# A change to a kernel

A Trainium2 kernel in raw Bass. Each change is traced through the code before it is run; then its result is given, and at the end why.

## The inputs

The reference program's inputs, by name, type and shape:

~~~text
x: float32 [16, 256, 512]
ctx_512: float32 [16, 256, 256]
fside_BxSxS_0: float32 [16, 256, 256]
L0_xattn_a_ln1_g: float32 [512]
L0_xattn_a_ln1_b: float32 [512]
L0_xattn_a_ln2_g: float32 [256]
L0_xattn_a_ln2_b: float32 [256]
L0_xattn_a_Wq: float32 [512, 512]
L0_xattn_a_bq: float32 [512]
L0_xattn_a_Wk: float32 [256, 512]
L0_xattn_a_bk: float32 [512]
L0_xattn_a_Wv: float32 [256, 512]
L0_xattn_a_bv: float32 [512]
L0_xattn_a_Wo: float32 [512, 512]
L0_xattn_a_bo: float32 [512]
L0_xattn_v_ln1_g: float32 [512]
L0_xattn_v_ln1_b: float32 [512]
L0_xattn_v_ln2_g: float32 [256]
L0_xattn_v_ln2_b: float32 [256]
L0_xattn_v_Wq: float32 [512, 512]
L0_xattn_v_bq: float32 [512]
L0_xattn_v_Wk: float32 [256, 512]
L0_xattn_v_bk: float32 [512]
L0_xattn_v_Wv: float32 [256, 512]
L0_xattn_v_bv: float32 [512]
L0_xattn_v_Wo: float32 [512, 512]
L0_xattn_v_bo: float32 [512]
L0_xattn_ln_g: float32 [512]
L0_xattn_ln_b: float32 [512]
L0_xattn_fc_W: float32 [512, 512]
L0_xattn_fc_b: float32 [512]
~~~

## The kernel

This version passes the check below. Parts that the changes do not touch are left out, as marked.

~~~python
from contextlib import ExitStack
import concourse.bass as bass
from concourse import mybir
F32 = mybir.dt.float32
F32R = mybir.dt.float32r
ALU = mybir.AluOpType
ACT = mybir.ActivationFunctionType
AX_X = mybir.AxisListType.X
P = 128
EPS = 1e-5
MODS = ("a", "v")
VECTORS = [((m, n), f"L0_xattn_{MODS[m]}_{n}") for m in (0, 1) for n in ("ln1_g", "ln2_g", "ln2_b", "bq", "bk", "bv")]
VECTORS += [(n, f"L0_xattn_{n}") for n in ("ln_g", "ln_b")]
def build(nc, a):
    B, S, D = a["x"].shape
    D2 = a["ctx_512"].shape[2]
    E = a["L0_xattn_a_Wq"].shape[1]
    DC, EC, D2C = D // P, E // P, D2 // P
    T = S // P
    TILES = 2 * T
    PAIRS = B // 2
    ROWS = TILES * P
    SCALE = float(E) ** -0.5
# ... lines 24 to 28 left out
    def par(m, name):
        return a[f"L0_xattn_{MODS[m]}_{name}"]
    ctx = ExitStack()
    with ctx:
        def sb(name, shape, dt=F32, stack=ctx):
            return stack.enter_context(nc.sbuf_tensor(name, shape, dt))
        def sem(name):
            return ctx.enter_context(nc.semaphore(name))
        prod = [ctx.enter_context(nc.psum_tensor(f"prod{k}", [P, 512], F32)) for k in range(4)]
        turn = [ctx.enter_context(nc.psum_tensor(f"turn{k}", [P, 512], F32)) for k in range(4)]
# ... lines 39 to 50 left out
        u_col = sb("u_col", [P, 2, D2C])
        w_row = sb("w_row", [P, 2, D])
        r0 = sb("r0", [P, TILES, 2])
        r0_scratch = sb("r0_scratch", [P, 2, D2C + EC])
        one_128th = sb("one_128th", [P, 1])
        minus_half = sb("minus_half", [P, TILES])
# ... lines 57 to 77 left out
        x_res = sb("x_res", [P, TILES, D])
        z1 = sb("z1", [P, TILES, D])
        z2 = sb("z2", [P, 2, TILES, D2])
        probs = sb("probs", [P, 2, 2, T, S])
        y = sb("y", [P, TILES, D])
        yn = sb("yn", [P, 2, D])
        first = ExitStack()
        WqT = [sb(f"WqT{m}", [P, EC, D], stack=first) for m in (0, 1)]
        w_diag = sb("w_diag", [P, 2, DC, P], stack=first)
        vec_rows = sb("vec_rows", [64, P], stack=first)
        w_scratch = sb("w_scratch", [P, D2 + 1], stack=first)
        norm_rows = sb("norm_rows", [P, 2, 2 * D + 2 * D2 + 1], stack=first)
        M_scaled = sb("M_scaled", [P, 2, DC, D2], stack=first)
        WkT = [sb(f"WkT{m}", [P, EC, D2 + 1], stack=first) for m in (0, 1)]
        first.close()
        z2r_hi = sb("z2r_hi", [P, 2, TILES, D2], F32R)
        z2r_lo = sb("z2r_lo", [P, 2, TILES, D2], F32R)
        z1T_hi = sb("z1T_hi", [P, DC, ROWS], F32R)
        z1T_lo = sb("z1T_lo", [P, DC, ROWS], F32R)
        z2T_hi = sb("z2T_hi", [P, 2, D2C, ROWS], F32R)
        z2T_lo = sb("z2T_lo", [P, 2, D2C, ROWS], F32R)
        tT_hi = sb("tT_hi", [P, 2, D2C, ROWS], F32R)
        tT_lo = sb("tT_lo", [P, 2, D2C, ROWS], F32R)
        second = ExitStack()
        bo_v = sb("bo_v", [P, D], stack=second)
        b2_rows = sb("b2_rows", [P, 2, D2], stack=second)
        scratch = sb("scratch", [P, D2], stack=second)
        fcW_b = sb("fcW_b", [P, DC, D], stack=second)
        Wo = [sb(f"Wo{m}", [P, EC, D], stack=second) for m in (0, 1)]
        second.close()
        WvT = [x_res[:, 2 * m:2 * m + 2, :].rearrange("p n d -> p (n d)").rearrange("p (c e) -> p c e", c=EC)
               for m in (0, 1)]
        fcW = y
        WA_scaled_sb = yn
        WqT_b1 = probs[:].rearrange("p b m t s -> p (b m t s)").rearrange("p (c e) -> p c e", c=EC)
        cT_hi = sb("cT_hi", [P, 2, 2, D2C, S], F32R)
        cT_lo = sb("cT_lo", [P, 2, 2, D2C, S], F32R)
        share_hi = sb("share_hi", [P, 4, 512], F32R)
        share_lo = sb("share_lo", [P, 4, 512], F32R)
        vec_at, NVEC = {}, 0
        for key, name in VECTORS:
            vec_at[key] = (NVEC, a[name].shape[0] // P)
            NVEC += vec_at[key][1]
        def vec_cols(key):
            at, c = vec_at[key]
            return vec[:, at:at + c]
        def col(kind, m, k0=0, k1=4):
            at = (kind * 2 + m) * 4
            return cols[:, at + k0:at + k1]
        r0_cols = cols[:, 32:34]
        u_b2 = cols[:, 34:36]
        G1S, BQ, W, BV = range(4)
        b1_row, g1_row = [[norm_rows[:, m, k * D:(k + 1) * D] for m in (0, 1)] for k in (0, 1)]
        g2_row = [norm_rows[:, m, 2 * D:2 * D + D2] for m in (0, 1)]
        b2_one_row = [norm_rows[:, m, 2 * D + D2:2 * D + 2 * D2 + 1] for m in (0, 1)]
        ld = {k: sem(k + "_loaded") for k in ("vec", "WqT1", "WkT0", "WkT1", "WvT0", "WvT1", "Wo0", "Wo1", "b2_rows", "fc_b",
                                              "fcW", "norm_rows0", "norm_rows1", "rows")}
        ld["WqT0"] = [sem("WqT0_left_loaded"), sem("WqT0_right_loaded")]
# ... lines 136 to 141 left out
        g1s_ready = sem("g1s_ready")
        products = sem("products")
        sums = sem("sums")
        bq_cols = sem("bq_cols")
        w_dots = sem("w_dots")
        diag_ready = sem("diag_ready")
        r0_parts = sem("r0_parts")
        r0_full = sem("r0_full")
        r0_ready = sem("r0_ready")
# ... lines 151 to 156 left out
        M_full = sem("M_full")
# ... lines 158 to 161 left out
        u_full = sem("u_full")
        u_ready = sem("u_ready")
# ... lines 164 to 188 left out
        zc_full, zc_hi, zc_lo = sem("zc_full"), sem("zc_hi"), sem("zc_lo")
# ... lines 190 to 214 left out
        def wait(eng, s, pair, per, n):
            v = pair * per + n
            if not isinstance(v, int) or v > 0:
                eng.wait_ge(s, v)
        def passes(hi_l, lo_l, hi_r, lo_r):
            return ((hi_l, hi_r), (hi_l, lo_r), (lo_l, hi_r))
        def steps(program):
            def run(eng):
                program(-1, False, True, True)
                program(0, True, True, True)
                with eng.Fori(1, PAIRS - 2) as i:
                    program(i, True, True, True)
                program(PAIRS - 2, True, True, False)
                program(PAIRS - 1, True, False, False)
            return run
        block = ctx.enter_context(nc.Block())
        @block.sync
        def _(sp):
            def load_x(p):
                for b in (0, 1):
                    sp.dma_start(x_in[:, b * T:(b + 1) * T, :].rearrange("p t d -> p (t d)"),
                                 x_rows[p, :, b, :]).then_inc(x_loaded, 16)
            def load_ctx(p, m):
                sp.dma_start(z2[:, m, :, :].rearrange("p (b t) d -> p b (t d)", b=2),
                             ctx_rows[m][p, :, :, :]).then_inc(ctx_loaded[m], 16)
            def load_res(p):
                for b in (0, 1):
                    sp.dma_start(x_res[:, b * T:(b + 1) * T, :].rearrange("p t d -> p (t d)"),
                                 x_rows[p, :, b, :]).then_inc(res_loaded, 16)
            def weight(dst, src, s):
                sp.dma_start(dst[:], src.rearrange("(c p) n -> p c n", p=P)).then_inc(s, 16)
            def row(dst, src, s):
                sp.dma_start(dst, src[None, :].to_broadcast([P, src.shape[0]])).then_inc(s, 16)
            sp.dma_start(vec_rows[0:NVEC, :], a["vectors"]).then_inc(ld["vec"], 16)
            weight(WkT[0], a["WkT0"], ld["WkT0"])
# ... lines 250 to 272 left out
            def body(i, back, front, norms):
                X, Y, Z = i, i + 1, i + 2
# ... lines 275 to 308 left out
        def _(pe):
            def mm(out, l, r, start, stop):
                return nc.tensor.matmul(out, l, r, start=start, stop=stop)
# ... lines 312 to 314 left out
            for m in (0, 1):
                pe.wait_ge(ld[f"WkT{m}"], 16)
                for j in range(DC):
                    k = m * DC + j
                    if j % 2 == 0 and j // 2 < len(ld[f"WqT{m}"]):
                        pe.wait_ge(ld[f"WqT{m}"][j // 2], 16)
                    if k >= 4:
                        pe.wait_ge(M_scaled_done, k - 3)
                        pe.wait_ge(w_dots, k - 3)
                    for e in range(EC):
                        last = mm(prod[k % 4][:, 0:D2 + 1], WqT[m][:, e, j * P:(j + 1) * P], WkT[m][:, e, :],
                                  e == 0, e == EC - 1)
                    last.then_inc(M_full, 1)
            pe.wait_ge(vec_ready, 1)
            pe.wait_ge(ones_ready, 1)
            def key_term(m):
                pe.wait_ge(M_scaled_done, DC + 3 + m)
                pe.wait_ge(w_dots, DC + 3 + m)
                pe.wait_ge(bq_cols, m + 1)
                for j in range(D2C):
                    for e in range(EC):
                        last = mm(prod[2 + m][:, j:j + 1], WkT[m][:, e, j * P:(j + 1) * P], col(BQ, m, e, e + 1),
                                  e == 0, e == EC - 1)
                last.then_inc(u_full, 1)
            for m in (0, 1):
                pe.wait_ge(diag_ready, m + 1)
# ... lines 341 to 343 left out
                if m == 0:
                    key_term(0)
            def row_terms():
                pe.wait_ge(r0_parts, 6)
                mm(prod[3][:, D2C:D2C + 2], ones[:], r0_cols, True, True).then_inc(r0_full, 1)
            def output_weights():
                for m in (0, 1):
                    pe.wait_ge(ld[f"WvT{m}"], 16)
                    pe.wait_ge(ld[f"Wo{m}"], 16)
                    for j in range(D2C):
                        k = m * D2C + j
                        wait(pe, zc_lo, 0, 4, k + 1)
                        for e in range(EC):
                            last = mm(turn[k][:], WvT[m][:, e, j * P:(j + 1) * P], Wo[m][:, e, :], e == 0, e == EC - 1)
                        last.then_inc(WA_full, 1)
            def constant_rows():
                wait(pe, exp_done, 0, 8, 2)
                pe.wait_ge(row_sums, 2 * EC)
                mm(prod[0][:], ones[:], c_row[:], True, True).then_inc(rows_full, 1)
                wait(pe, exp_done, 0, 8, 4)
                pe.wait_ge(f_parts, 2)
                mm(prod[1][:], ones[:], f_row[:], True, False)
                mm(prod[1][:], ones[:], fcW_b[:, 0, :], False, False)
                mm(prod[1][:], ones[:], fcW_b[:, 1, :], False, True).then_inc(rows_full, 1)
            def body(i, back, front, norms):
                X, Y = i, i + 1
                def turn_z1(k):
                    if k == 0 and back:
                        wait(pe, z1_ready, Y, 4, 4)
                    if not back and k >= 2:
                        pe.wait_ge(w_ready, k - 1)
                    wait(pe, pt_lo, X, 4, k + 1)
                    for n in range(TILES):
                        if k == 0 and not back:
                            pe.wait_ge(z1_ready, n + 1)
                        last = nc.tensor.transpose(turn[k][:, n * P:(n + 1) * P], z1[:, n, k * P:(k + 1) * P], ident[:])
                    last.then_inc(zx_full, 1)
                def context(k):
                    b, m = divmod(k, 2)
                    wait(pe, pt_lo, X, 4, k + 1)
                    wait(pe, out_ready, X - 1, 4, k + 1)
                    if isinstance(i, int) and i == 0 and k < 2:
                        pe.wait_ge(rows_ready, k + 1)
                    if b == 0:
                        wait(pe, z2r_lo_done, X, 2, m + 1)
                    for j in range(D2C):
                        for kt in range(T):
                            l = (z2r_hi[:, m, b * T + kt, j * P:(j + 1) * P], z2r_lo[:, m, b * T + kt, j * P:(j + 1) * P])
                            r = (share_hi[:, k, kt * S:(kt + 1) * S], share_lo[:, k, kt * S:(kt + 1) * S])
                            for q, (ll, rr) in enumerate(passes(*l, *r)):
                                last = mm(prod[k][:, j * S:(j + 1) * S], ll, rr, kt == 0 and q == 0,
                                          kt == T - 1 and q == 2)
                    last.then_inc(c_full, 1)
                def project(k):
                    m, j = divmod(k, D2C)
                    if back:
                        wait(pe, c_lo, X, 4, k + 1)
                    elif k < 2:
                        pe.wait_ge(M_lo_done[0], DC)
                    else:
                        pe.wait_ge(M_lo_done[1], DC)
                        pe.wait_ge(u_ready, 2)
                        pe.wait_ge(r0_ready, 1)
                    for c in range(DC):
                        if k == 0:
                            wait(pe, zx_lo, Y, 4, c + 1)
                        l = (M_hi[:, m, c, j * P:(j + 1) * P], M_lo[:, m, c, j * P:(j + 1) * P])
                        for q, (ll, rr) in enumerate(passes(*l, z1T_hi[:, c, :], z1T_lo[:, c, :])):
                            last = mm(prod[k][:], ll, rr, c == 0 and q == 0, c == DC - 1 and q == 2)
                    last.then_inc(t_full, 1)
                def turn_z2(k):
                    m, j = divmod(k, D2C)
                    wait(pe, z2_ready, Y, 8, 4 * m + 4)
                    wait(pe, zx_lo, Y, 4, k + 1)
                    for n in range(TILES):
                        last = nc.tensor.transpose(turn[k][:, n * P:(n + 1) * P], z2[:, m, n, j * P:(j + 1) * P], ident[:])
                    last.then_inc(zc_full, 1)
                def output(n):
# ... lines 422 to 428 left out
                    for m in (0, 1):
                        for j in range(D2C):
                            l = (cT_hi[:, b, m, j, t * P:(t + 1) * P], cT_lo[:, b, m, j, t * P:(t + 1) * P])
                            for q, (ll, rr) in enumerate(passes(*l, WA_hi[:, m, j, :], WA_lo[:, m, j, :])):
                                last = mm(prod[n][:], ll, rr, (m, j, q) == (0, 0, 0), (m, j, q) == (1, D2C - 1, 2))
                    last.then_inc(f_full, 1)
                def scores(k):
# ... lines 436 to 450 left out
                def turn_y(n):
                    wait(pe, yn_ready, X, 4, n + 1)
                    if front:
                        wait(pe, zc_lo, Y, 4, n + 1)
                    for c in range(DC):
                        last = nc.tensor.transpose(turn[n][:, c * P:(c + 1) * P], yn[:, n % 2, c * P:(c + 1) * P], ident[:])
                    last.then_inc(yt_full, 1)
                def linear(n):
                    wait(pe, yt_lo, X, 4, n + 1)
                    if front:
                        wait(pe, exp_done, Y, 8, 2 * n + 2)
                    for c in range(DC):
                        l = (share_hi[:, n, c * P:(c + 1) * P], share_lo[:, n, c * P:(c + 1) * P])
                        for q, (ll, rr) in enumerate(passes(*l, fc_hi[:, c, :], fc_lo[:, c, :])):
                            last = mm(prod[n][:], ll, rr, c == 0 and q == 0, c == DC - 1 and q == 2)
                    last.then_inc(h_full, 1)
                def turn_probs(k):
# ... lines 468 to 471 left out
                    else:
                        pe.wait_ge(WA_scaled, k + 1)
                        pe.wait_ge(row_sums, 2 * EC)
                    for kt in range(T):
                        for t in range(T):
                            last = nc.tensor.transpose(turn[k][:, kt * S + t * P:kt * S + (t + 1) * P],
                                                       probs[:, b, m, t, kt * P:(kt + 1) * P], ident[:])
                    last.then_inc(pt_full, 1)
                for k in range(4):
                    if front:
                        turn_z1(k)
                    if back:
                        context(k)
                if not back:
                    key_term(1)
                if front:
                    for k in range(4):
                        project(k)
                        turn_z2(k)
                        if not back and k == 0:
                            row_terms()
                for n in range(4):
                    if back:
                        output(n)
                        if n >= 2:
                            turn_y(n - 2)
                if not front:
                    linear(0)
                for k in range(4):
                    if front:
                        scores(k)
                    if back and k in (1, 2):
                        turn_y(k + 1)
                if not back:
                    output_weights()
                for n in range(4):
# ... lines 508 to 514 left out
                if front:
                    turn_probs(3)
                if not back:
                    constant_rows()
            steps(body)(pe)
        @block.scalar
        def _(act):
            def hi(out, in_, **kw):
                return nc.scalar.activation(out, in_, ACT.Identity if "bias" in kw else ACT.Copy, **kw)
            def hi_M(m, j):
                act.wait_ge(M_scaled_done, m * DC + j + 1)
                hi(M_hi[:, m, j, :], M_scaled[:, m, j, :]).then_inc(M_hi_done, 1)
            def sum_products(m):
                act.wait_ge(products, m + 1)
                for e in range(EC):
                    nc.scalar.activation(WqT_b1[:, e, :], WqT_b1[:, e, :], ACT.Copy,
                                         accum_out=col(BQ, m, e, e + 1)).then_inc(sums, 1)
            def diagonals(m):
                for j in range(DC):
                    act.wait_ge(w_dots, m * DC + j + 1)
                    last = hi(w_diag[:, m, j, :], ident[:], scale=col(W, m, j, j + 1))
                last.then_inc(diag_ready, 1)
            act.wait_ge(ident_ready, 1)
            hi_M(0, 0)
            hi_M(0, 1)
            sum_products(0)
            hi_M(0, 2)
            hi_M(0, 3)
            diagonals(0)
            for j in range(DC):
                hi_M(1, j)
            diagonals(1)
            sum_products(1)
            def hi_fc():
                act.wait_ge(ld["fcW"], 16)
                for c in range(DC):
                    hi(fc_hi[:, c, :], fcW[:, c, :], scale=vec_cols("ln_g")[:, c:c + 1]).then_inc(fc_hi_done, 1)
            def hi_WA():
                for m in (0, 1):
                    for j in range(D2C):
                        k = m * D2C + j
                        act.wait_ge(WA_full, k + 1)
                        if k >= 2:
                            act.wait_ge(WA_lo_done, k - 1)
                        hi(WA_scaled_sb[:, k % 2, :], turn[k][:],
                           scale=vec_cols((m, "ln2_g"))[:, j:j + 1]).then_inc(WA_scaled, 1)
                        act.wait_ge(WA_scaled, k + 1)
                        hi(WA_hi[:, m, j, :], WA_scaled_sb[:, k % 2, :]).then_inc(WA_hi_done, 1)
            def rows_c_f():
                for k, row in enumerate((c_row, f_row)):
                    act.wait_ge(rows_full, k + 1)
                    nc.scalar.activation(row[:], prod[k][:], ACT.Copy).then_inc(rows_ready, 1)
            def body(i, back, front, norms):
                X, Y = i, i + 1
                def sum_product(k):
                    n, m = divmod(k, 2)
                    slot = probs[:, k % 4 // 2, k % 2, :, :].rearrange("p t s -> p (t s)")
                    wait(act, r_product, Y, 8, k + 1)
                    nc.scalar.activation(slot, slot, ACT.Copy, accum_out=r_sum[:, n, m:m + 1]).then_inc(r_summed, 1)
                def hi_y(n):
                    wait(act, yt_full, X, 4, n + 1)
                    hi(share_hi[:, n, :], turn[n][:]).then_inc(yt_hi, 1)
                def exp(k):
                    b, m = divmod(k, 2)
                    wait(act, bias_ready, Y, 4, k + 1)
                    for t in range(T):
                        nc.scalar.activation(probs[:, b, m, t, :], prod[k][:, t * S:(t + 1) * S], ACT.Exp,
                                             bias=exp_bias[:, b, m, t:t + 1],
                                             accum_out=exp_sum[:, b, m, t:t + 1]).then_inc(exp_done, 1)
                def normalise(k):
                    b, m = divmod(k, 2)
                    wait(act, inv_ready, Y, 4, k + 1)
                    for t in range(T):
                        nc.scalar.activation(probs[:, b, m, t, :], probs[:, b, m, t, :], ACT.Copy,
                                             scale=exp_inv[:, b, m, t:t + 1]).then_inc(probs_ready, 1)
                for k in range(4):
                    if front:
                        wait(act, zx_full, Y, 4, k + 1)
                        hi(z1T_hi[:, k, :], turn[k][:]).then_inc(zx_hi, 1)
                    if back:
                        b, m = divmod(k, 2)
                        wait(act, c_full, X, 4, k + 1)
                        hi(cT_hi[:, b, m, :, :].rearrange("p j s -> p (j s)"), prod[k][:]).then_inc(c_hi, 1)
                    if back and front and k >= 2:
                        sum_product(2 * k - 4)
                        sum_product(2 * k - 3)
                if not back:
                    for k in range(4):
                        sum_product(k)
                if front:
                    for k in range(4):
                        m, j = divmod(k, D2C)
                        if j == 0:
                            wait(act, z2_ready, Y, 8, 4 * m + 4)
                            hi(z2r_hi[:, m, :, :].rearrange("p n d -> p (n d)"),
                               z2[:, m, :, :].rearrange("p n d -> p (n d)")).then_inc(z2r_hi_done, 1)
                        wait(act, t_full, Y, 4, k + 1)
                        hi(tT_hi[:, m, j, :], prod[k][:], bias=u_col[:, m, j:j + 1]).then_inc(t_hi, 1)
                        wait(act, zc_full, Y, 4, k + 1)
                        hi(z2T_hi[:, m, j, :], turn[k][:]).then_inc(zc_hi, 1)
                        sum_product(k + 4)
                if back:
                    for n in range(3):
                        hi_y(n)
                if not back:
                    hi_fc()
                if front:
# ... lines 622 to 624 left out
                if front:
# ... lines 626 to 631 left out
                    normalise(3)
                    if not back:
                        hi_WA()
                    for k in range(4):
# ... lines 636 to 641 left out
        def _(dve):
            def lo(out, in_, h):
                return nc.vector.tensor_tensor(out, in_, h.bitcast(F32), ALU.subtract)
            def lo_scaled(out, in_, s, h):
                return nc.vector.scalar_tensor_tensor(out, in_, s, h.bitcast(F32), ALU.mult, ALU.subtract)
            def x_bn_stats(p):
                wait(dve, x_loaded, p, 32, 32)
                for n in range(TILES):
                    nc.vector.bn_stats(x_bn[:, n, :], x_in[:, n, :]).then_inc(x_bn_done, 1)
            def x_bn_wait(p):
                wait(dve, x_bn_done, p, 4, 4)
            def x_bn_aggr():
                for n in range(TILES):
                    nc.vector.bn_aggr(x_mv[:, n, :], x_bn[:, n, :]).then_inc(x_stats, 1)
            def norm_x(p, n):
                wait(dve, x_rstd_done, p, 1, 1)
                nc.vector.tensor_scalar(z1[:, n, :], x_in[:, n, :], x_mv[:, n, 0:1], x_rstd[:, n:n + 1],
                                        ALU.subtract, ALU.mult).then_inc(z1_ready, 1)
            def ctx_bn_stats(p, m):
                wait(dve, ctx_loaded[m], p, 16, 16)
                for n in range(TILES):
                    nc.vector.bn_stats(ctx_bn[:, m, n, :], z2[:, m, n, :]).then_inc(ctx_bn_done, 1)
            def ctx_bn_wait(p, m):
                wait(dve, ctx_bn_done, p, 8, 4 * m + 4)
            def ctx_bn_aggr(m):
                for n in range(TILES):
                    nc.vector.bn_aggr(ctx_mv[:, m, n, :], ctx_bn[:, m, n, :]).then_inc(ctx_stats, 1)
            def norm_ctx(p, m):
                wait(dve, ctx_rstd_done, p, 2, m + 1)
                for n in range(TILES):
                    nc.vector.tensor_scalar(z2[:, m, n, :], z2[:, m, n, :], ctx_mv[:, m, n, 0:1],
                                            ctx_rstd[:, m, n:n + 1], ALU.subtract, ALU.mult).then_inc(z2_ready, 1)
            nc.vector.memset(ones[:], 1.0).then_inc(ones_ready, 1)
            dve.wait_ge(vec_turned, 1)
            nc.vector.tensor_copy(vec[:, 0:NVEC], turn[3][:, 0:NVEC]).then_inc(vec_ready, 1)
            dve.wait_ge(vec_ready, 1)
            for m in (0, 1):
                nc.vector.tensor_scalar(col(G1S, m), vec_cols((m, "ln1_g")), SCALE, None, ALU.mult).then_inc(g1s_ready, 1)
            dve.wait_ge(g1s_ready, 2)
            def lo_M(j):
                dve.wait_ge(M_hi_done, DC + j + 1)
                lo(M_lo[:, 1, j, :], M_scaled[:, 1, j, :], M_hi[:, 1, j, :]).then_inc(M_lo_done[1], 1)
            for k in range(2 * DC):
                m, j = divmod(k, DC)
                dve.wait_ge(ld[f"norm_rows{m}"], 16)
                dve.wait_ge(M_full, k + 1)
                nc.vector.scalar_tensor_tensor(M_scaled[:, m, j, :], prod[k % 4][:, 0:D2], col(G1S, m, j, j + 1),
                                               g2_row[m], ALU.mult, ALU.mult).then_inc(M_scaled_done, 1)
                if k > 0:
                    dve.wait_ge(w_dots, k)
                nc.vector.tensor_tensor_reduce(w_scratch[:], prod[k % 4][:, 0:D2 + 1], b2_one_row[m], 1.0, 0.0, ALU.mult,
                                               ALU.add, col(W, m, j, j + 1)).then_inc(w_dots, 1)
                if k == 3:
                    x_bn_stats(0)
                    x_bn_wait(0)
                    x_bn_aggr()
            def w_rows(m):
                dve.wait_ge(w_full, m + 1)
                nc.vector.scalar_tensor_tensor(w_row[:, m, :], turn[2 + m][:], SCALE, g1_row[m], ALU.mult,
                                               ALU.mult).then_inc(w_ready, 1)
            w_rows(0)
            for n in range(TILES):
                norm_x(0, n)
            w_rows(1)
            ctx_bn_stats(0, 0)
            ctx_bn_wait(0, 0)
            ctx_bn_aggr(0)
            dve.wait_ge(w_ready, 2)
            def key_terms():
                for m in (0, 1):
                    dve.wait_ge(u_full, m + 1)
                    nc.vector.scalar_tensor_tensor(u_col[:, m, :], prod[2 + m][:, 0:D2C], SCALE, vec_cols((m, "ln2_g")),
                                                   ALU.mult, ALU.mult).then_inc(u_ready, 1)
                    nc.vector.tensor_tensor_reduce(r0_scratch[:, m, 0:D2C], prod[2 + m][:, 0:D2C], vec_cols((m, "ln2_b")),
                                                   1.0, 0.0, ALU.mult, ALU.add, u_b2[:, m:m + 1]).then_inc(r0_parts, 1)
                    nc.vector.tensor_tensor_reduce(r0_scratch[:, m, D2C:D2C + EC], col(BQ, m), vec_cols((m, "bk")),
                                                   1.0, 0.0, ALU.mult, ALU.add, r0_cols[:, m:m + 1]).then_inc(r0_parts, 1)
                dve.wait_ge(r0_parts, 4)
                nc.vector.tensor_tensor(r0_cols, r0_cols, u_b2, ALU.add).then_inc(r0_parts, 2)
            def row_terms():
                dve.wait_ge(r0_full, 1)
                for n in range(TILES):
                    last = nc.vector.tensor_scalar(r0[:, n, :], prod[3][:, D2C:D2C + 2], SCALE, None, ALU.mult)
                last.then_inc(r0_ready, 1)
            def value_bias(k):
                m, half = divmod(k, 2)
                if k == 0:
                    dve.wait_ge(ld["b2_rows"], 32)
                if half == 0:
                    dve.wait_ge(ld[f"WvT{m}"], 16)
                for e in (2 * half, 2 * half + 1):
                    if m + e:
                        dve.wait_ge(dots, m * EC + e)
                    nc.vector.tensor_tensor_reduce(scratch[:], WvT[m][:, e, :], b2_rows[:, m, :], 1.0, 0.0, ALU.mult,
                                                   ALU.add, col(BV, m, e, e + 1)).then_inc(dots, 1)
                if half:
                    dve.wait_ge(dots, (m + 1) * EC)
                    nc.vector.tensor_tensor(col(BV, m), col(BV, m), vec_cols((m, "bv")), ALU.add).then_inc(bv_ready, 1)
            def output_row(k):
                m, half = divmod(k, 2)
                if half == 0:
                    dve.wait_ge(ld[f"Wo{m}"], 16)
                    dve.wait_ge(bv_ready, m + 1)
                for e in (2 * half, 2 * half + 1):
                    if m + e == 0:
                        dve.wait_ge(rows_begun, 3)
                    else:
                        dve.wait_ge(row_sums, m * EC + e)
                    nc.vector.scalar_tensor_tensor(c_row[:], Wo[m][:, e, :], col(BV, m, e, e + 1), c_row[:], ALU.mult,
                                                   ALU.add).then_inc(row_sums, 1)
            def lo_fc(c):
                dve.wait_ge(fc_hi_done, c + 1)
                lo_scaled(fc_lo[:, c, :], fcW[:, c, :], vec_cols("ln_g")[:, c:c + 1], fc_hi[:, c, :]).then_inc(fc_lo_done, 1)
            def body(i, back, front, norms):
                X, Y, Z = i, i + 1, i + 2
                for k in range(4):
                    if front:
                        wait(dve, zx_hi, Y, 4, k + 1)
                        lo(z1T_lo[:, k, :], turn[k][:], z1T_hi[:, k, :]).then_inc(zx_lo, 1)
                    if back:
                        b, m = divmod(k, 2)
                        wait(dve, c_hi, X, 4, k + 1)
                        lo(cT_lo[:, b, m, :, :].rearrange("p j s -> p (j s)"), prod[k][:],
                           cT_hi[:, b, m, :, :].rearrange("p j s -> p (j s)")).then_inc(c_lo, 1)
                if not back:
                    key_terms()
                    norm_ctx(0, 0)
                    ctx_bn_stats(0, 1)
                    ctx_bn_wait(0, 1)
                    ctx_bn_aggr(1)
                    for j in range(DC):
                        lo_M(j)
                    dve.wait_ge(M_lo_done[1], DC)
                    row_terms()
                    norm_ctx(0, 1)
                if norms and back:
                    x_bn_stats(Z)
                if front:
                    for k in range(4):
                        m, j = divmod(k, D2C)
                        wait(dve, t_hi, Y, 4, k + 1)
                        if norms and back and k == 0:
                            x_bn_wait(Z)
                        nc.vector.scalar_tensor_tensor(tT_lo[:, m, j, :], prod[k][:], u_col[:, m, j:j + 1],
                                                       tT_hi[:, m, j, :].bitcast(F32), ALU.add,
                                                       ALU.subtract).then_inc(t_lo, 1)
                        if norms and back and k == 0:
                            x_bn_aggr()
                        wait(dve, zc_hi, Y, 4, k + 1)
                        lo(z2T_lo[:, m, j, :], turn[k][:], z2T_hi[:, m, j, :]).then_inc(zc_lo, 1)
                        if isinstance(i, int) and i == 0:
                            lo_fc(k)
                if isinstance(i, int) and i == 0:
                    dve.wait_ge(fc_lo_done, DC)
                def norm_x_tiles(n0, n1):
                    wait(dve, r_product, Y, 8, 8)
                    for n in range(n0, n1):
                        norm_x(Z, n)
                if norms and back:
                    norm_x_tiles(0, TILES - 2)
                def norm_y(n):
                    wait(dve, y_rstd_done, X, 4, n + 1)
                    if n >= 2:
                        wait(dve, yt_full, X, 4, n - 1)
                    nc.vector.tensor_scalar(yn[:, n % 2, :], y[:, n, :], y_mv[:, n, 0:1], y_rstd[:, n:n + 1],
                                            ALU.subtract, ALU.mult).then_inc(yn_ready, 1)
                def lo_y(n):
                    wait(dve, yt_hi, X, 4, n + 1)
                    lo(share_lo[:, n, :], turn[n][:], share_hi[:, n, :]).then_inc(yt_lo, 1)
                def invert(k):
                    b, m = divmod(k, 2)
                    wait(dve, exp_done, Y, 8, 2 * k + 2)
                    nc.vector.reciprocal(exp_inv[:, b, m, :], exp_sum[:, b, m, :]).then_inc(inv_ready, 1)
                def row_max(k):
                    b, m = divmod(k, 2)
                    wait(dve, s_full, Y, 4, k + 1)
                    nc.vector.tensor_reduce(neg_max[:, b, m, :], prod[k][:].rearrange("p (t s) -> p t s", t=T),
                                            AX_X, ALU.max, negate=True).then_inc(max_ready, 1)
                if back:
                    for n in range(4):
                        wait(dve, f_full, X, 4, n + 1)
                        wait(dve, res_ready, X, 4, n + 1)
                        wait(dve, stored[n // T], X - 1, 16, 16)
                        nc.vector.tensor_tensor(y[:, n, :], prod[n][:], x_res[:, n, :], ALU.add).then_inc(y_ready, 1)
                        if n > 0:
                            norm_y(n - 1)
# ... lines 828 to 872 left out
                for n in range(4):
# ... lines 874 to 878 left out
                    if back:
                        wait(dve, h_full, X, 4, n + 1)
                        wait(dve, yf_ready, X, 4, n + 1)
                        nc.vector.tensor_tensor(y[:, n, :], prod[n][:], y[:, n, :], ALU.add).then_inc(out_ready, 1)
                    if norms:
                        if n >= 2:
# ... lines 885 to 893 left out
            steps(body)(dve)
        @block.gpsimd
        def _(pool):
            nc.gpsimd.memset(ident[:], 0.0).then_inc(zeroed, 1)
            pool.wait_ge(zeroed, 1)
            nc.gpsimd.affine_select(out=ident[:], in_=ident[:], compare_op=ALU.not_equal, fill=1.0, base=0,
                                    pattern=[[-1, P]], channel_multiplier=1).then_inc(ident_ready, 1)
            nc.gpsimd.memset(minus_half[:], -0.5).then_inc(zeroed, 1)
            nc.gpsimd.memset(eps[:], EPS).then_inc(zeroed, 1)
            nc.gpsimd.memset(one_128th[:], 1.0 / P).then_inc(zeroed, 1)
            pool.wait_ge(zeroed, 4)
            def rstd(ve, out, mv, width, stats, stats_at, ve_done, ve_at, done):
                wait(pool, stats, *stats_at)
                nc.gpsimd.tensor_tensor(ve, mv, eps[:, 0:width], ALU.add).then_inc(ve_done, 1)
                wait(pool, ve_done, *ve_at)
                nc.gpsimd.tensor_tensor(out, ve, minus_half[:, 0:width], ALU.pow).then_inc(done, 1)
            def rstd_x(p):
                rstd(x_ve[:], x_rstd[:], x_mv[:, :, 1], TILES, x_stats, (p, 4, 4), x_ve_done, (p, 1, 1), x_rstd_done)
            def rstd_ctx(p, m):
                rstd(ctx_ve[:, m, :], ctx_rstd[:, m, :], ctx_mv[:, m, :, 1], TILES, ctx_stats, (p, 8, 4 * m + 4),
                     ctx_ve_done, (p, 2, m + 1), ctx_rstd_done)
            def product(m):
                pool.wait_ge(ld[f"norm_rows{m}"], 16)
                for loaded in ld[f"WqT{m}"]:
                    pool.wait_ge(loaded, 16)
                if m:
                    pool.wait_ge(sums, EC)
                nc.gpsimd.tensor_tensor(WqT_b1, WqT[m][:], b1_row[m][:, None, :].to_broadcast([P, EC, D]),
                                        ALU.mult).then_inc(products, 1)
            def bq_column(m):
                pool.wait_ge(sums, (m + 1) * EC)
                nc.gpsimd.tensor_tensor(col(BQ, m), col(BQ, m), vec_cols((m, "bq")), ALU.add).then_inc(bq_cols, 1)
            def lo_M(j):
                pool.wait_ge(M_hi_done, j + 1)
                nc.gpsimd.tensor_tensor(M_lo[:, 0, j, :], M_scaled[:, 0, j, :], M_hi[:, 0, j, :].bitcast(F32),
                                        ALU.subtract).then_inc(M_lo_done[0], 1)
            pool.wait_ge(vec_ready, 1)
            product(0)
            for j in range(DC):
                lo_M(j)
            bq_column(0)
            rstd_x(0)
            product(1)
            bq_column(1)
            pool.wait_ge(w_ready, 2)
            def linear_row_products():
                pool.wait_ge(ld["fcW"], 16)
                nc.gpsimd.tensor_tensor(fcW_b[:], fcW[:], vec_cols("ln_b")[:, :, None].to_broadcast([P, DC, D]),
                                        ALU.mult).then_inc(f_parts, 1)
            def linear_row_sum():
                pool.wait_ge(f_parts, 1)
                nc.gpsimd.tensor_tensor(fcW_b[:, 0:2, :], fcW_b[:, 0:2, :], fcW_b[:, 2:4, :], ALU.add).then_inc(f_parts, 1)
            def lo_WA(k):
                m, j = divmod(k, D2C)
                pool.wait_ge(WA_hi_done, k + 1)
                nc.gpsimd.tensor_tensor(WA_lo[:, m, j, :], WA_scaled_sb[:, k % 2, :], WA_hi[:, m, j, :].bitcast(F32),
                                        ALU.subtract).then_inc(WA_lo_done, 1)
            def body(i, back, front, norms):
                X, Y, Z = i, i + 1, i + 2
                if front:
                    wait(pool, z1_ready, Y, 4, 4)
                    for k in range(2 * TILES):
                        n, m = divmod(k, 2)
                        if k < 4:
                            wait(pool, pt_full, X, 4, k + 1)
                        else:
                            wait(pool, r_summed, Y, 8, k - 3)
                        nc.gpsimd.tensor_tensor(probs[:, k % 4 // 2, k % 2, :, :].rearrange("p t s -> p (t s)"),
                                                z1[:, n, :], w_row[:, m, :], ALU.mult).then_inc(r_product, 1)
                        if not back and k in (1, 3):
                            rstd_ctx(0, k // 2)
                if back:
                    wait(pool, res_loaded, X, 32, 32)
                    if isinstance(i, int) and i == 0:
                        pool.wait_ge(rows_ready, 1)
                    for n in range(TILES):
                        nc.gpsimd.tensor_tensor(x_res[:, n, :], x_res[:, n, :], c_row[:], ALU.add).then_inc(res_ready, 1)
                if norms and back:
                    rstd_x(Z)
                if not back:
                    pool.wait_ge(ld["fc_b"], 16)
                    pool.wait_ge(ld["rows"], 32)
                    nc.gpsimd.tensor_tensor(c_row[:], c_row[:], bo_v[:], ALU.add).then_inc(rows_begun, 1)
                    nc.gpsimd.tensor_tensor(f_row[:], f_row[:], one_128th[:].to_broadcast([P, D]),
                                            ALU.mult).then_inc(rows_begun, 1)
                    pool.wait_ge(rows_begun, 2)
                    nc.gpsimd.tensor_tensor(c_row[:], c_row[:], one_128th[:].to_broadcast([P, D]),
                                            ALU.mult).then_inc(rows_begun, 1)
                def lo_z2_rows():
                    for m in (0, 1):
                        wait(pool, z2r_hi_done, Y, 2, m + 1)
                        nc.gpsimd.tensor_tensor(z2r_lo[:, m, :, :].rearrange("p n d -> p (n d)"),
                                                z2[:, m, :, :].rearrange("p n d -> p (n d)"),
                                                z2r_hi[:, m, :, :].rearrange("p n d -> p (n d)").bitcast(F32),
                                                ALU.subtract).then_inc(z2r_lo_done, 1)
# ... lines 989 to 994 left out
                if front:
                    wait(pool, r_summed, Y, 8, 8)
                    if not back:
                        pool.wait_ge(r0_ready, 1)
                    nc.gpsimd.tensor_tensor(r_sb[:], r_sum[:], r0[:], ALU.add).then_inc(r_ready, 1)
                    wait(pool, r_ready, Y, 1, 1)
                    for k in range(4):
                        b, m = divmod(k, 2)
                        wait(pool, max_ready, Y, 4, k + 1)
                        r = r_sb[:, b * T:(b + 1) * T, m]
                        nc.gpsimd.tensor_tensor(neg_top[:, b, m, :], neg_max[:, b, m, :], r, ALU.subtract).then_inc(top_ready, 1)
                        wait(pool, top_ready, Y, 4, k + 1)
                        nc.gpsimd.tensor_tensor(exp_bias[:, b, m, :], neg_top[:, b, m, :], r, ALU.add).then_inc(bias_ready, 1)
                if back:
                    if isinstance(i, int) and i == 0:
                        pool.wait_ge(rows_ready, 2)
                    for n in range(TILES):
                        wait(pool, yn_ready, X, 4, n + 1)
                        nc.gpsimd.tensor_tensor(y[:, n, :], y[:, n, :], f_row[:], ALU.add).then_inc(yf_ready, 1)
                if not back:
                    lo_z2_rows()
# ... lines 1016 to 1026 left out
def kernel(**inputs):
# ... lines 1028 to 1042 left out
    for name, value in laid.items():
        v = _np.ascontiguousarray(value)
        arrays[f"in_{name}_dram"] = v
        aps[name] = nc.dram_tensor(f"in_{name}_dram", v.shape, _mybir.dt.from_np(v.dtype), kind="ExternalInput").ap()
    aps["out"] = nc.dram_tensor("out_0_dram", inputs["x"].shape, _mybir.dt.float32, kind="ExternalOutput").ap()
# ... lines 1048 to 1051 left out
~~~

## The check

Each version is built for the chip and then run in the instruction-level simulator with its race detector on. The run must end, and the outputs must be finite and agree with the reference within bounds. A version can fail by a data race, a semaphore race, a deadlock, NaN or inf, wrong values, a read of memory that it has not written, or a refusal by the build. The simulator fills memory that was never written with NaN and refuses most reads of bytes that still belong to an earlier tile. The race detector takes semaphore waits and drains, with what follows from them, as order. Queue order serves between TensorE's matmuls and transposes, except in the row-tile case below; on another engine it does not order a compute instruction's write after an earlier compute instruction's read, whatever the distance. It also counts as data races, when nothing orders them, two engines on one PSUM bank and 32-partition quadrant, reads included; two matmuls from different row tiles of one tiling mode into one bank and quadrant; and two Pool instructions in which different Q7 cores both read or both write the same 16 partitions, the cores being counted from each operand's start partition. A wait on an engine's compute instruction covers its earlier compute instructions. Most reads of SBUF or PSUM bytes last written under another tensor's name are refused, padding included.

## Change 1, to the kernel above

~~~diff
--- before.py
+++ after.py
@@ -88,7 +88,7 @@
         w_scratch = sb("w_scratch", [P, D2 + 1], stack=first)
         norm_rows = sb("norm_rows", [P, 2, 2 * D + 2 * D2 + 1], stack=first)
         M_scaled = sb("M_scaled", [P, 2, DC, D2], stack=first)
-        WkT = [sb(f"WkT{m}", [P, EC, D2 + 1], stack=first) for m in (0, 1)]
+        WkT = {m: sb(f"WkT{m}", [P, EC, D2 + 1], stack=first) for m in (1, 0)}
         first.close()
         z2r_hi = sb("z2r_hi", [P, 2, TILES, D2], F32R)
         z2r_lo = sb("z2r_lo", [P, 2, TILES, D2], F32R)
@@ -109,7 +109,7 @@
                for m in (0, 1)]
         fcW = y
         WA_scaled_sb = yn
-        WqT_b1 = probs[:].rearrange("p b m t s -> p (b m t s)").rearrange("p (c e) -> p c e", c=EC)
+        WqT_b1 = [probs[:].rearrange("p b m t s -> p (b m t s)").rearrange("p (c e) -> p c e", c=EC), WqT[1]]
         cT_hi = sb("cT_hi", [P, 2, 2, D2C, S], F32R)
         cT_lo = sb("cT_lo", [P, 2, 2, D2C, S], F32R)
         share_hi = sb("share_hi", [P, 4, 512], F32R)
@@ -402,8 +402,9 @@
                         pe.wait_ge(M_lo_done[0], DC)
                     else:
                         pe.wait_ge(M_lo_done[1], DC)
-                        pe.wait_ge(u_ready, 2)
-                        pe.wait_ge(r0_ready, 1)
+                        pe.wait_ge(u_ready, k - 1)
+                        if k == 3:
+                            pe.wait_ge(r0_ready, 1)
                     for c in range(DC):
                         if k == 0:
                             wait(pe, zx_lo, Y, 4, c + 1)
@@ -482,13 +483,13 @@
                         turn_z1(k)
                     if back:
                         context(k)
-                if not back:
-                    key_term(1)
                 if front:
                     for k in range(4):
                         project(k)
                         turn_z2(k)
                         if not back and k == 0:
+                            key_term(1)
+                        if not back and k == 1:
                             row_terms()
                 for n in range(4):
                     if back:
@@ -527,7 +528,7 @@
             def sum_products(m):
                 act.wait_ge(products, m + 1)
                 for e in range(EC):
-                    nc.scalar.activation(WqT_b1[:, e, :], WqT_b1[:, e, :], ACT.Copy,
+                    nc.scalar.activation(WqT_b1[m][:, e, :], WqT_b1[m][:, e, :], ACT.Copy,
                                          accum_out=col(BQ, m, e, e + 1)).then_inc(sums, 1)
             def diagonals(m):
                 for j in range(DC):
@@ -544,7 +545,6 @@
             for j in range(DC):
                 hi_M(1, j)
             diagonals(1)
-            sum_products(1)
             def hi_fc():
                 act.wait_ge(ld["fcW"], 16)
                 for c in range(DC):
@@ -599,6 +599,7 @@
                         sum_product(2 * k - 4)
                         sum_product(2 * k - 3)
                 if not back:
+                    sum_products(1)
                     for k in range(4):
                         sum_product(k)
                 if front:
@@ -707,15 +708,16 @@
             ctx_bn_wait(0, 0)
             ctx_bn_aggr(0)
             dve.wait_ge(w_ready, 2)
-            def key_terms():
-                for m in (0, 1):
-                    dve.wait_ge(u_full, m + 1)
-                    nc.vector.scalar_tensor_tensor(u_col[:, m, :], prod[2 + m][:, 0:D2C], SCALE, vec_cols((m, "ln2_g")),
-                                                   ALU.mult, ALU.mult).then_inc(u_ready, 1)
-                    nc.vector.tensor_tensor_reduce(r0_scratch[:, m, 0:D2C], prod[2 + m][:, 0:D2C], vec_cols((m, "ln2_b")),
-                                                   1.0, 0.0, ALU.mult, ALU.add, u_b2[:, m:m + 1]).then_inc(r0_parts, 1)
-                    nc.vector.tensor_tensor_reduce(r0_scratch[:, m, D2C:D2C + EC], col(BQ, m), vec_cols((m, "bk")),
-                                                   1.0, 0.0, ALU.mult, ALU.add, r0_cols[:, m:m + 1]).then_inc(r0_parts, 1)
+            dve.wait_ge(products, 2)
+            def key_term(m):
+                dve.wait_ge(u_full, m + 1)
+                nc.vector.scalar_tensor_tensor(u_col[:, m, :], prod[2 + m][:, 0:D2C], SCALE, vec_cols((m, "ln2_g")),
+                                               ALU.mult, ALU.mult).then_inc(u_ready, 1)
+                nc.vector.tensor_tensor_reduce(r0_scratch[:, m, 0:D2C], prod[2 + m][:, 0:D2C], vec_cols((m, "ln2_b")),
+                                               1.0, 0.0, ALU.mult, ALU.add, u_b2[:, m:m + 1]).then_inc(r0_parts, 1)
+                nc.vector.tensor_tensor_reduce(r0_scratch[:, m, D2C:D2C + EC], col(BQ, m), vec_cols((m, "bk")),
+                                               1.0, 0.0, ALU.mult, ALU.add, r0_cols[:, m:m + 1]).then_inc(r0_parts, 1)
+            def row_parts():
                 dve.wait_ge(r0_parts, 4)
                 nc.vector.tensor_tensor(r0_cols, r0_cols, u_b2, ALU.add).then_inc(r0_parts, 2)
             def row_terms():
@@ -764,7 +766,7 @@
                         lo(cT_lo[:, b, m, :, :].rearrange("p j s -> p (j s)"), prod[k][:],
                            cT_hi[:, b, m, :, :].rearrange("p j s -> p (j s)")).then_inc(c_lo, 1)
                 if not back:
-                    key_terms()
+                    key_term(0)
                     norm_ctx(0, 0)
                     ctx_bn_stats(0, 1)
                     ctx_bn_wait(0, 1)
@@ -772,8 +774,9 @@
                     for j in range(DC):
                         lo_M(j)
                     dve.wait_ge(M_lo_done[1], DC)
-                    row_terms()
                     norm_ctx(0, 1)
+                    key_term(1)
+                    row_parts()
                 if norms and back:
                     x_bn_stats(Z)
                 if front:
@@ -791,6 +794,8 @@
                         lo(z2T_lo[:, m, j, :], turn[k][:], z2T_hi[:, m, j, :]).then_inc(zc_lo, 1)
                         if isinstance(i, int) and i == 0:
                             lo_fc(k)
+                        if not back and k == 1:
+                            row_terms()
                 if isinstance(i, int) and i == 0:
                     dve.wait_ge(fc_lo_done, DC)
                 def norm_x_tiles(n0, n1):
@@ -917,8 +922,8 @@
                 for loaded in ld[f"WqT{m}"]:
                     pool.wait_ge(loaded, 16)
                 if m:
-                    pool.wait_ge(sums, EC)
-                nc.gpsimd.tensor_tensor(WqT_b1, WqT[m][:], b1_row[m][:, None, :].to_broadcast([P, EC, D]),
+                    pool.wait_ge(M_full, 2 * DC)
+                nc.gpsimd.tensor_tensor(WqT_b1[m][:], WqT[m][:], b1_row[m][:, None, :].to_broadcast([P, EC, D]),
                                         ALU.mult).then_inc(products, 1)
             def bq_column(m):
                 pool.wait_ge(sums, (m + 1) * EC)
@@ -934,7 +939,6 @@
             bq_column(0)
             rstd_x(0)
             product(1)
-            bq_column(1)
             pool.wait_ge(w_ready, 2)
             def linear_row_products():
                 pool.wait_ge(ld["fcW"], 16)
@@ -962,6 +966,8 @@
                                                 z1[:, n, :], w_row[:, m, :], ALU.mult).then_inc(r_product, 1)
                         if not back and k in (1, 3):
                             rstd_ctx(0, k // 2)
+                        if not back and k == 1:
+                            bq_column(1)
                 if back:
                     wait(pool, res_loaded, X, 32, 32)
                     if isinstance(i, int) and i == 0:
~~~

### Trace

1. Hunks in order.
   - WkT becomes a dict, with WkT1 allocated below WkT0.
   - WqT_b1 becomes a list: [view of probs, WqT[1]].
   - PE `project`: k=2 waits `u_ready` 1; k=3 waits `u_ready` 2 and `r0_ready` 1.
   - PE: `key_term(1)` moves after turn_z2(0), and `row_terms` after turn_z2(1).
   - ACT: `sum_products` indexes WqT_b1[m]; the m=1 call moves after the four z1T_hi copies.
   - DVE: adds `wait_ge(products, 2)`; key_terms splits into key_term(0), key_term(1) and row_parts; row_terms moves into the k==1 trip.
   - Pool: product(1) waits `M_full` 8 and writes WqT[1] in place; bq_column(1) moves after trip k=1 of the row products.

2. Shapes: four-wide loops and 512-column banks give D=E=512, D2=256, S=256, so EC=DC=4, D2C=2, T=2 and ROWS=512. Offsets in the `first` region, up to small alignment:
   - WqT0 0-8192, WqT1 8192-16384, w_diag 16384-20480, vec_rows to 20992, w_scratch to 22020.
   - norm_rows 22020-34316, with row 1 from 28168 (b1_row[1] 28168-30216).
   - M_scaled 34316-42508, WkT1 42508-46620, WkT0 46620-50732.

   Overlays:
   - z2r_hi 0-8192, z2r_lo 8192-16384, z1T_hi 16384-24576, z1T_lo 24576-32768.
   - z2T_hi 32768-40960, z2T_lo 40960-49152, tT_hi 49152-57344, each with slices of 2048.

   The total is unchanged.

3. Can an overlay reach WkT1 before the later key_term(1) reads it? ACT writes tT_hi(0,0), 49152-51200, once `t_full` reaches 1, possibly while key_term(1) runs. In the new order those bytes are the tail of WkT0, whose last reader key_term(0) precedes project(0) on PE. The Trainium skill says matmuls complete in program order, so `t_full` covers it. z2T_hi(0,0), 32768-34816, misses WkT1. z2T_lo(0,0), 40960-43008, does touch it, but DVE writes it after its own `dve.wait_ge(u_full, m + 1)` with m=1, which follows PE's reads. Closed.

4. Product(1) in place: PE reads WqT[1] for M_full 5..8. Pool's `pool.wait_ge(M_full, 2 * DC)` orders the overwrite after all eight. Output and first input are identical fp32 SBUF patterns, so each core stays on its own partitions. WqT_b1[0][:] is a slice of a view, and WqT[1] accepts the same three-index slices. The operands are legal.

5. Who overwrites WqT1 before ACT has summed it? Only z2r_lo, on Pool, in lo_z2_rows after `z2r_hi_done`. ACT issues z2r_hi behind sum_products(1), and a wait on an ACT instruction covers earlier ones; Pool has also waited sums 8. The z2r_hi write lies entirely over WqT0. Its PE reads reach ACT through DVE's M_scaled work and z2_ready; its Pool read through products 1.

6. Product(1) reads b1_row[1], 28168-30216, while z1T_lo(1) covers 26624-28672 and z1T_lo(2) continues to 30720. Previously ACT's products wait ahead of zx_hi supplied the order. Now the added `dve.wait_ge(products, 2)` precedes every z1T_lo write. z1T_hi ends at 24576, so it reaches only row 0: b1_row[0] is covered by ACT's products 1 wait, and g1_row[0] by PE's w_ready waits at turns 2 and 3 (z1T_hi(3) starts at 22528, and g1_row[0] at 24068). Closed.

7. Probs: product(0) and sum_products(0) use all 8192 bytes. Row products 0..3 overwrite them. Is losing product(1)'s sums wait harmful? bq_column(0) still executes `pool.wait_ge(sums, (m + 1) * EC)` = 4 before them, ordering after all four in-place ACT operations. The m=1 sums no longer touch probs.

8. BQ column 1: ACT waits products 2 and increments sums to 5..8; Pool waits 8 after product k=1 and sets bq_cols to 2. PE key_term(1) waits bq_cols 2, then DVE waits u_full 2 before reading col(BQ,1). Each semaphore has one incrementing engine on the printed lines.

9. prod[2]: key_term(0) leaves columns 0:2, and DVE increments u_ready to 1 before its tensor_tensor_reduce reads the same bank. Does project(2) overwrite too early, with only u_ready 1? It also waits `M_lo_done[1]`, DC = 4. DVE's lo_M calls follow key_term(0), so that wait covers the reduce. Closed.

10. prod[3]: key_term(1) waits M_scaled_done 8 and w_dots 8, so the old M readers are finished. DVE reads it; r0_parts goes 1,2 then 3,4, and row_parts makes 6. PE row_terms waits 6 before writing columns 2:4, so no bank is shared in time. DVE row_terms waits r0_full 1; project(3) waits r0_ready 1, after both DVE readers. Meanwhile project(2) uses another bank. The start flag clears bits, not the data already consumed.

11. u_col, first trips: tT_hi(0,0) reads m=0. ACT has waited z2_ready 4, from norm_ctx(0,0), which follows DVE key_term(0).

12. u_col, trip k=2: z2_ready 8 now comes from norm_ctx(0,1) before key_term(1), and project(2) itself waits only u_ready 1. Is the ACT bias read of u_col[:,1,0] unordered? PE's queue is project(1), turn_z2(1), row_terms, project(2). row_terms performs `pe.wait_ge(r0_parts, 6)`, which follows the u_col write. ACT's t_full 3 inherits that order, and DVE's tT_lo inherits it from t_hi 3. Trip k=3 additionally has u_ready 2. This suspicion closes.

13. Deadlock by hand:
    - DVE's products wait needs Pool product(1), which needs M_full 8, sums 4, bq_column(0) and x_stats 4, all produced earlier.
    - z1T copies need only z1_ready, w_ready and zx_hi. ACT then sums m=1.
    - Pool, after k=1, does rstd_ctx(0,0) first, using ctx_stats 4 already issued before DVE's body, then waits sums 8.
    - DVE norm_ctx(0,0) gets ctx_rstd_done 1; its ctx statistics for m=1 let Pool pass k=3; norm_ctx(0,1) follows.
    - PE project(0) needs M_lo_done[0] 4 and zx_lo 4; turn_z2(0) needs z2_ready 4; neither needs DVE key_term(1).
    - PE key_term(1) then releases DVE, and row_parts precedes its front loop.
    - DVE k=0 and k=1 need t_hi and zc_hi 1 and 2. ACT sum_product(4) and (5) need r_product 5 and 6, whose r_summed 1 and 2 precede them.
    - PE row_terms finds r0_parts 6 and DVE row_terms finds r0_full 1; project(2) and project(3) follow.
    No cycle appears.

14. Remaining: M_scaled[1] reads by lo_M precede z2T_hi(1,0), because PE project(2) waits M_lo_done[1]. z2T_lo(0,0) over M_scaled's tail follows DVE's own M_lo_done wait. Pool r0 reads wait r0_ready. Middle and final pair iterations skip the `not back` code. Parts of the SP program, body, output, scores and turn_probs are left out, and nothing printed there conflicts.

15. Weighing: the sums keep their operands, so values stay. The riskiest new access is ACT's read of u_col[:,1,0] at trip k=2, closed by `pe.wait_ge(r0_parts, 6)` ahead of project(2). Next is tT_hi over WkT, closed by the swapped allocation. No fault was found; the forecast is a pass.

Verdict before the run: it passes the check (chance of passing: 90 in 100).

### Result

The version passed the check.

## Why change 1 passed

A near version failed with a data race:

~~~text
RaceCondition: Single-core race (core 0)
WRITE(z2T_hi) without proper synchronization with prior op READ(WkT1) which is PE instruction #82, but this WRITE is only synchronized with PE instructions through #81.
Prior Instruction I-321 :  PE Matmult wait:S[bq_cols]>=2 out=[dt.float32@prod3_set:[[512, 128], [1, 1]]] in=[dt.float32@cols_set+12:[[36, 128], [1, 1]], dt.float32@WkT1_set:[[1028, 128], [1, 128]]] start_tensor_calc=True stop_tensor_calc=False tile_size=(128, 128) tile_position=(0, 0) 
[cut]
~~~

From that version to this one:

~~~diff
--- before.py
+++ after.py
@@ -88,7 +88,6 @@
         w_scratch = sb("w_scratch", [P, D2 + 1], stack=first)
         norm_rows = sb("norm_rows", [P, 2, 2 * D + 2 * D2 + 1], stack=first)
-        WkT = {1: sb("WkT1", [P, EC, D2 + 1], stack=first)}
         M_scaled = sb("M_scaled", [P, 2, DC, D2], stack=first)
-        WkT[0] = sb("WkT0", [P, EC, D2 + 1], stack=first)
+        WkT = {m: sb(f"WkT{m}", [P, EC, D2 + 1], stack=first) for m in (1, 0)}
         first.close()
         z2r_hi = sb("z2r_hi", [P, 2, TILES, D2], F32R)
~~~

Moving `key_term(1)` behind `turn_z2(0)` makes WkT1 live longer. ACT may write `z2T_hi[:, 0, 0, :]` once `zc_full` reaches 1, which says nothing about the later key matmuls.

Offsets from the start of the `first` region, up to small alignment, decide the case. M_scaled occupies 34316-42508 and, with `for m in (1, 0)`, WkT1 42508-46620 and WkT0 46620-50732. All of z2T_hi is 32768-40960, so no slice reaches WkT1. z2T_lo starts at 40960 and does reach it, but DVE writes it after `key_term(1)`, whose `dve.wait_ge(u_full, m + 1)` waits for 2. The tail under tT_hi (from 49152) is WkT0, last read by `key_term(0)`, before `project(0)`.

The near version put WkT1 before M_scaled, at 34316-38428. The first z2T_hi slice, 32768-34816, then covers its first few hundred bytes. The message names that pair: WRITE(z2T_hi) against READ(WkT1), PE instruction #82, with `wait:S[bq_cols]>=2`, the first matmul of `key_term(1)`. The write was ordered only through #81, which agrees with `turn_z2(0)` coming just before.

The rule comes from the message and the check: a wait on an engine's compute instruction covers it and that engine's earlier compute instructions, not later ones. The pass shows the simulated order; a chip run is not run.

The trace in hindsight. Step 3 decided it: it placed z2T_hi clear of WkT1 and closed z2T_lo with the `u_full` wait, and step 2's offsets recount correctly. One false statement: step 13, "z1T copies need only z1_ready, w_ready and zx_hi". The ACT copy waits `zx_full`, and `zx_hi` is what it increments for DVE's lo copy; no cycle follows from this. Step 14 partly rests on left-out lines. The result settles in the simulator the u_col order of step 12, the shared banks of steps 9 and 10, and the absence of deadlock in step 13.

To carry over. When a matmul group that reads an overlaid buffer moves later on its queue, compute the byte ranges and check each overlay write that an earlier-issued signal releases. Either the placement must miss those bytes, or a wait must cover the moved reads.
